# A change to a kernel

A Trainium2 kernel in Tile for eight cores. Each change is traced through the code before it is run; then its result is given, and at the end why.

## The inputs

From the reference program:

~~~python
kernel_name = 'mk_adj_resnorm_d2_adj_512_681569'
~~~

The reference program's inputs, by name, type and shape, before any split over the cores:

~~~text
x: bfloat16 [4096, 512]
adj: bfloat16 [4096, 4096]
L0_gnn_Wq: bfloat16 [512, 512]
L0_gnn_bq: bfloat16 [512]
L0_gnn_Wk: bfloat16 [512, 512]
L0_gnn_bk: bfloat16 [512]
L0_gnn_Wv: bfloat16 [512, 512]
L0_gnn_bv: bfloat16 [512]
L1_gnn_W: bfloat16 [8, 512, 64]
L1_gnn_b: bfloat16 [8, 64]
L1_gnn_a_self: bfloat16 [8, 64]
L1_gnn_a_neigh: bfloat16 [8, 64]
~~~

## The kernel

This version passes the check below.

~~~python
import math
from concourse import bass, mybir
from concourse.libnrt import PhysicalAddress, logical_to_physical_core_id
from concourse.replica_groups import get_dma_mask_from_physical
GROUPS = [list(range(8))]
ACT = mybir.ActivationFunctionType
ALU = mybir.AluOpType
AX = mybir.AxisListType
BF = mybir.dt.bfloat16
F32 = mybir.dt.float32
N, D, H, HD = 4096, 512, 8, 64
P = 128
ROWS = N // 8
NT = ROWS // P
DC = D // P
MT = N // P
XT = 64
LN_EPS = 1e-5
THR = 1.15 * 1024 * (2.0**25 / 1e10) ** 2
def input_shard_spec():
    return {"adj": (("core_a", "core_b", "hbm"), None)}
def kernel(tc, ins, outs):
    nc = tc.nc
    x, adj, out = ins["x"], ins["adj"], outs[0]
    wq, bq, wk = ins["L0_gnn_Wq"], ins["L0_gnn_bq"], ins["L0_gnn_Wk"]
    wv, bv = ins["L0_gnn_Wv"], ins["L0_gnn_bv"]
    w1, b1 = ins["L1_gnn_W"], ins["L1_gnn_b"]
    a_self, a_neigh = ins["L1_gnn_a_self"], ins["L1_gnn_a_neigh"]
    from contextlib import ExitStack
    with ExitStack() as es:
        pool = lambda **k: es.enter_context(tc.tile_pool(**k))
        const = pool(name="const", bufs=1)
        big = pool(name="big", bufs=1)
        work = pool(name="work", bufs=2)
        small = pool(name="small", bufs=4)
        man = lambda *e: tc.manual_schedule(engines=set(e))
        PE, AC, DV, SP, PL = (
            mybir.EngineType.PE, mybir.EngineType.Activation, mybir.EngineType.DVE, mybir.EngineType.SP, mybir.EngineType.Pool,
        )
        ones = const.tile([P, D], BF, name="ones")
        nc.vector.memset(ones[:], 1.0)
        ident_f = const.tile([P, P], F32, name="ident_f")
        nc.gpsimd.memset(ident_f[:], 1.0)
        nc.gpsimd.affine_select(
            out=ident_f[:], in_=ident_f[:], pattern=[[-1, P]], compare_op=ALU.is_equal,
            fill=0.0, base=0, channel_multiplier=1,
        )
        ident = const.tile([P, P], BF, name="ident")
        nc.vector.tensor_copy(ident[:], ident_f[:])
        mhalf = const.tile([P, 1], F32, name="mhalf")
        nc.gpsimd.memset(mhalf[:], -0.5)
        upper_f = const.tile([P, P], F32, name="upper_f")
        nc.gpsimd.memset(upper_f[:], 1.0)
        nc.gpsimd.affine_select(
            out=upper_f[:], in_=upper_f[:], pattern=[[1, P]], compare_op=ALU.is_gt,
            fill=0.0, base=0, channel_multiplier=-1,
        )
        upper = const.tile([P, P], BF, name="upper")
        nc.vector.tensor_copy(upper[:], upper_f[:])
        iota8 = const.tile([P, 8], F32, name="iota8")
        nc.gpsimd.iota(iota8[:], [[1, 8]], base=0, channel_multiplier=0, allow_small_or_imprecise_dtypes=True)
        iota_row = const.tile([P, P], BF, name="iota_row")
        nc.gpsimd.iota(iota_row[:], [[1, P]], base=0, channel_multiplier=0, allow_small_or_imprecise_dtypes=True)
        A = [None] * NT
        x_own = const.tile([P, NT, D], BF, name="x_own")
        wqk = big.tile([P, 2, DC, D], BF, name="wqk", tag="A", bufs=4)
        for t in range(3):
            A[t] = big.tile([P, N], BF, name=f"A{t}", tag="A", bufs=4)
        bqc = const.tile([P, DC], BF, name="bqc")
        bvb = const.tile([P, D], BF, name="bvb")
        b1b = const.tile([P, D], BF, name="b1b")
        a_b = const.tile([P, 2, D], BF, name="a_b")
        wvn = work.tile([P, DC, D], BF, name="wvn", tag="s2", bufs=6)
        w1s = const.tile([P, DC, H, HD], BF, name="w1s")
        pid = nc.scalar.partition_id()
        after = lambda i, on: tc.add_manual_dep(
            i.ins, on.ins.name, mybir.DependencyInfo(mybir.DependencyClass.Sync, mybir.DependencyReason.DATA),
            reason="leave the DMA queues to the broadcasts",
        )
        with man(SP, AC):
            for c in range(DC):
                nc.sync.dma_start(out=wqk[:, 0, c], in_=wq[c * P : (c + 1) * P, :])
                nc.sync.dma_start(out=wqk[:, 1, c], in_=wk[c * P : (c + 1) * P, :])
            nc.scalar.dma_start(
                out=x_own[:], in_=x[bass.ds(pid * ROWS, ROWS), :].rearrange("(t p) d -> p t d", p=P)
            )
            with nc.allow_non_contiguous_dma(reason="tiny bias column load"):
                nc.gpsimd.dma_start(out=bqc[:], in_=bq[:].rearrange("(c p) -> p c", p=P))
            nc.sync.dma_start(out=wvn[:], in_=wv[:, :].rearrange("(c p) d -> p c d", p=P))
            nc.sync.dma_start(out=A[0][:], in_=adj[0:P, :])
            nc.gpsimd.dma_start(out=bvb[:], in_=bv[:].rearrange("(a d) -> a d", a=1).partition_broadcast(P))
        dram = pool(name="dram", bufs=1, space=bass.MemoryType.DRAM)
        F_dram = dram.tile([N, D], BF, name="F_dram")
        F_slot = F_dram[:, :].rearrange("(t r p) f -> t r p f", t=NT, p=P)
        ps_t = es.enter_context(tc.tile_pool(name="ps_t", bufs=2, space=bass.MemoryType.PSUM))
        ps_a = es.enter_context(tc.tile_pool(name="ps_a", bufs=2, space=bass.MemoryType.PSUM))
        x_ownT = const.tile([P, NT, DC, P], BF, name="x_ownT")
        V_own = big.tile([P, NT, D], BF, name="V_own", tag="own")
        G = work.tile([P, DC, D], BF, name="G", tag="s2", bufs=6)
        xT = big.tile([P, NT, 8, DC * P], BF, name="xT", tag="xT")
        V = big.tile([P, NT, 8, D], BF, name="V", tag="V")
        HS = 0.5 / math.sqrt(D)
        qb = const.tile([P, DC], F32, name="qb")
        qT = const.tile([P, DC, ROWS], BF, name="qT")
        wvT = big.tile([P, DC, D], BF, name="wvT", tag="wvT")
        act_copy, dve_copy = nc.scalar.copy, nc.vector.tensor_copy
        def transpose_wv():
            for h2 in range(2):
                pt = ps_t.tile([P, 2, 512], BF, name="ptx", tag="tr")
                for j in range(2):
                    for a in range(4):
                        nc.tensor.transpose(
                            pt[:, j, a * P : (a + 1) * P], wvn[:, a, (2 * h2 + j) * P : (2 * h2 + j + 1) * P], ident[:],
                        )
                [act_copy, dve_copy][h2](wvT[:, 2 * h2 : 2 * h2 + 2, :], pt[:])
        def make_V(t):
            ps = ps_a.tile([P, D], F32, name="psv", tag="acc")
            for c in range(DC):
                nc.tensor.matmul(ps[:], lhsT=x_ownT[:, t, c, :], rhs=wvT[:, c, :], start=c == 0, stop=c == DC - 1)
            nc.vector.tensor_tensor(V_own[:, t, :], ps[:], bvb[:], ALU.add)
            inc = cc.remote_dma_broadcast_einops(V[:, t], V_own[:, t], remote_sem=vs[t], repeat="R p f -> S p R f")
            cc.wait_inc(vs[t], inc, acquire=[V[:, t]])
        post_marker = []
        s2, p_, nmax, mxs, sums_ = {}, {}, {}, {}, {}
        def s_quarter(t, q, ps_s):
            if q == 0:
                mxs[t] = small.tile([P, 4], F32, name="mx", tag="mx")
                s2[t] = []
            ps = ps_s.tile([P, 8, P], F32, name="pss", tag="s")
            for j in range(2):
                for dc in range(DC):
                    nc.tensor.matmul(
                        ps[:, 4 * j : 4 * j + 4, :], lhsT=qT[:, dc, t * P : (t + 1) * P],
                        rhs=xT[:, q, 4 * j : 4 * j + 4, dc * P : (dc + 1) * P], start=dc == 0, stop=dc == DC - 1,
                    )
            sq = work.tile([P, 8, P], F32, name="sq", tag="s2", bufs=6)
            last = nc.vector.tensor_tensor_reduce(
                out=sq[:], in0=ps[:], in1=A[t][:].rearrange("p (r t j) -> p t r j", t=NT, j=P)[:, q], scale=2.0,
                scalar=-3.0e38, op0=ALU.add, op1=ALU.max, accum_out=mxs[t][:, q : q + 1],
            )
            s2[t].append(sq)
            post_marker.append(last)
            if q == 3:
                nm = small.tile([P, 1], F32, name="nm", tag="nm")
                nc.vector.tensor_reduce(nm[:], mxs[t][:], AX.X, ALU.max, negate=True)
                nmax[t] = nm
        def exp_q(t, q):
            if q == 0:
                sums_[t] = small.tile([P, 4], F32, name="sums", tag="sums")
                p_[t] = []
            p = work.tile([P, 8, P], BF, name="p", tag="p", bufs=8)
            nc.scalar.activation(
                p[:], s2[t][q][:], ACT.Exp, bias=nmax[t][:], scale=1.0, accum_out=sums_[t][:, q : q + 1]
            )
            p_[t].append(p)
        pT_, av_ = {}, {}
        def pt_q(t, q):
            pt = ps_t.tile([P, 8, P], BF, name="ptp", tag="tr")
            for a in range(8):
                nc.tensor.transpose(pt[:, a, :], p_[t][q][:, a, :], ident[:])
            pT = work.tile([P, 8, P], BF, name="pT", tag="pT", bufs=4)
            nc.scalar.copy(pT[:], pt[:])
            pT_[t, q] = pT
        def av_q(t, q):
            if q == 0:
                av_[t] = ps_a.tile([P, D], F32, name="av", tag="acc")
            for a in range(8):
                nc.tensor.matmul(
                    av_[t][:], lhsT=pT_[t, q][:, a, :], rhs=V[:, q, a, :],
                    start=q == 0 and a == 0, stop=q == 3 and a == 7,
                )
        halves = const.tile([P, 2, 8], BF, name="halves")
        vals = const.tile([P, NT, 8], F32, name="vals")
        idx = const.tile([P, NT, 8], mybir.dt.uint32, name="idx")
        rows = const.tile([P, NT, 8], mybir.dt.uint32, name="rows")
        tie = const.tile([P, NT, 8], F32, name="tie")
        cnt = const.tile([P, NT], F32, name="cnt")
        ext = const.tile([P, 2, NT], BF, name="ext")
        base = const.tile([P, NT], F32, name="base")
        pos = const.tile([P, NT, 8], F32, name="pos")
        hl_i = const.tile([P, NT, 8, 2], mybir.dt.uint32, name="hl_i")
        hl = const.tile([P, NT, 8, 2], BF, name="hl")
        KX = 4
        nsq = const.tile([P, DC, 2, H], F32, name="nsq")
        wr = const.tile([P, DC, 2, H, HD // 4], BF, name="wr")
        nsb = const.tile([P, H], BF, name="nsb")
        fl = const.tile([P, 2], BF, name="fl")
        gd = const.tile([P, 4, NT], F32, name="gd")
        okc = const.tile([P, 4], F32, name="okc")
        bad_i = const.tile([P, 1], mybir.dt.int32, name="bad_i")
        def bound_part(c):
            wa = work.tile([P, 2, H, HD], BF, name="wa", tag="w")
            nc.gpsimd.tensor_tensor(
                wa[:], w1s[:, c : c + 1].to_broadcast([P, 2, H, HD]),
                a_b[:].rearrange("p k (h d) -> p k h d", h=H), ALU.mult,
            )
            n = HD // 2
            nc.gpsimd.tensor_tensor(wa[:, :, :, :n], wa[:, :, :, :n], wa[:, :, :, n:], ALU.add)
            n = HD // 4
            nc.gpsimd.tensor_tensor(wr[:, c], wa[:, :, :, :n], wa[:, :, :, n : 2 * n], ALU.add)
        def bound_sum():
            ns = small.tile([P, H], F32, name="ns", tag="ns")
            nc.vector.tensor_reduce(nsq[:], wr[:], AX.X, ALU.add)
            nc.vector.tensor_tensor(nsq[:], nsq[:], nsq[:], ALU.mult)
            nc.vector.tensor_reduce(ns[:], nsq[:].rearrange("p c k h -> p h c k"), AX.XY, ALU.add)
            nc.vector.tensor_copy(nsb[:], ns[:])
        def bound_mm():
            nc.tensor.matmul(psx[:, 6 : 6 + H], lhsT=ones[:, :P], rhs=nsb[:], start=True, stop=True)
        def bound_fin():
            nc.vector.tensor_reduce(okc[:, 0:1], psx[:, 6 : 6 + H], AX.X, ALU.max)
            nc.vector.tensor_scalar(okc[:, 1:2], okc[:, 0:1], THR, None, ALU.mult)
        def check_rows():
            am = vals[:, :, 0]
            nc.vector.tensor_scalar(gd[:, 0], am, -1.0, None, ALU.add)
            nc.vector.tensor_tensor(gd[:, 0], gd[:, 0], gd[:, 0], ALU.mult)
            nc.vector.tensor_scalar(gd[:, 0], gd[:, 0], okc[:, 1:2], None, ALU.is_ge)
            nc.vector.tensor_scalar(gd[:, 1], am, 2.0**-10, None, ALU.is_ge)
            nc.vector.tensor_scalar(gd[:, 2], am, 1e20, None, ALU.is_le)
            nc.vector.tensor_scalar(gd[:, 3], tie[:, :, KX + 1], 0.0, None, ALU.is_equal)
            for k in range(1, 4):
                nc.vector.tensor_tensor(gd[:, 0], gd[:, 0], gd[:, k], ALU.mult)
            for k in (2, 1):
                nc.vector.tensor_tensor(gd[:, 0, :k], gd[:, 0, :k], gd[:, 0, k : 2 * k], ALU.add)
            nc.vector.tensor_copy(fl[:, 0:1], gd[:, 0, 0:1])
            nc.vector.tensor_tensor(fl[:, 1:2], ext[:, 0, NT - 1 :], ext[:, 1, NT - 1 :], ALU.add)
        def check_fin():
            nc.tensor.matmul(psx[:, 14:16], lhsT=ones[:, :P], rhs=fl[:], start=True, stop=True)
            nc.vector.tensor_scalar(okc[:, 1:2], psx[:, 14:15], ROWS - 0.5, None, ALU.is_ge)
            nc.vector.tensor_scalar(okc[:, 2:3], psx[:, 15:16], XT + 0.5, None, ALU.is_le)
            nc.vector.tensor_scalar(okc[:, 3:4], okc[:, 0:1], 800.0, None, ALU.is_le)
            nc.vector.tensor_tensor(okc[:, 1:2], okc[:, 1:2], okc[:, 2:3], ALU.mult)
            nc.vector.tensor_tensor(okc[:, 1:2], okc[:, 1:2], okc[:, 3:4], ALU.mult)
            nc.vector.tensor_scalar(bad_i[:], okc[:, 1:2], -1.0, 1.0, ALU.mult, ALU.add)
        def prep_max(t):
            nc.vector.max(vals[:, t], A[t][:])
            tie_count(t)
        def prep_idx(t):
            nc.vector.max_index(idx[:, t], vals[:, t], A[t][:])
        def tie_count(t):
            nc.vector.tensor_scalar(tie[:, t], vals[:, t], vals[:, t, 0:1], None, ALU.is_equal)
            nc.vector.tensor_reduce(cnt[:, t : t + 1], tie[:, t], AX.X, ALU.add)
        def tie_split():
            nc.vector.tensor_scalar(rows[:], idx[:], 9, 7, ALU.logical_shift_right, ALU.logical_shift_left)
            nc.vector.tensor_scalar(hl_i[:, :, :, 0], idx[:], 384, 3, ALU.bitwise_and, ALU.logical_shift_left)
            nc.vector.scalar_tensor_tensor(hl_i[:, :, :, 1], idx[:], 127, rows[:], ALU.bitwise_and, ALU.bitwise_or)
            nc.vector.tensor_tensor(rows[:], hl_i[:, :, :, 0], hl_i[:, :, :, 1], ALU.bitwise_or)
            nc.vector.tensor_scalar(hl_i[:, :, :, 0], rows[:], 6, None, ALU.logical_shift_right)
            nc.vector.tensor_scalar(hl_i[:, :, :, 1], rows[:], 63, None, ALU.bitwise_and)
            nc.gpsimd.tensor_copy(hl[:], hl_i[:])
        def tie_ext(t0, t1):
            nc.gpsimd.tensor_scalar(ext[:, 0, t0:t1], cnt[:, t0:t1], -1.0, None, ALU.add)
            if t0 == 0:
                nc.gpsimd.memset(ext[:, 1, 0:1], 0.0)
            for t in range(max(1, t0), t1):
                nc.gpsimd.tensor_tensor(ext[:, 1, t : t + 1], ext[:, 1, t - 1 : t], ext[:, 0, t - 1 : t], ALU.add)
        def tie_prefix(t0, t1):
            nc.tensor.matmul(psx[:, 2 + t0 : 2 + t1], lhsT=upper[:], rhs=ext[:, 0, t0:t1], start=True, stop=False)
            nc.tensor.matmul(psx[:, 2 + t0 : 2 + t1], lhsT=ones[:, :P], rhs=ext[:, 1, t0:t1], start=False, stop=True)
        def tie_base(t0, t1):
            nc.vector.tensor_copy(base[:, t0:t1], psx[:, 2 + t0 : 2 + t1])
        def tie_onehot(t):
            nc.gpsimd.tensor_scalar(pos[:, t], iota8[:], base[:, t : t + 1], None, ALU.add)
            nc.gpsimd.tensor_tensor(pos[:, t], pos[:, t], tie[:, t], ALU.mult)
            nc.gpsimd.tensor_scalar(pos[:, t], pos[:, t], -1.0, None, ALU.add)
            for k in range(1, KX + 1):
                nc.gpsimd.tensor_scalar(oh_all[:, t, k - 1], iota_row[:], pos[:, t, k : k + 1], None, ALU.is_equal)
        def tie_mm(t):
            for k in range(1, KX + 1):
                nc.tensor.matmul(
                    psx[:, 0:2], lhsT=oh_all[:, t, k - 1], rhs=hl[:, t, k], start=t == 0 and k == 1, stop=t == NT - 1 and k == KX,
                )
                nc.tensor.matmul(
                    pss[:, t * P : (t + 1) * P], lhsT=oh_all[:, t, k - 1], rhs=ident[:], start=k == 1, stop=k == KX,
                )
        S = const.tile([P, ROWS], BF, name="S")
        xi_f = const.tile([P, 2], F32, name="xi_f")
        xi_g = const.tile([P, 1], F32, name="xi_g")
        xi = const.tile([P, 1], mybir.dt.uint32, name="xi")
        def tie_fin():
            nc.vector.tensor_copy(xi_f[:], psx[:, 0:2])
            nc.vector.scalar_tensor_tensor(xi_g[:], xi_f[:, 0:1], 64.0, xi_f[:, 1:2], ALU.mult, ALU.add)
            nc.vector.tensor_copy(xi[:], xi_g[:])
        post = {}
        cx1, epsc = [], []
        rs_ = {}
        def post_0(t):
            ssum = small.tile([P, 1], F32, name="ssum", tag="ssum")
            nc.vector.tensor_reduce(ssum[:], sums_[t][:], AX.X, ALU.add)
            rs = small.tile([P, 1], F32, name="rs", tag="rs")
            nc.vector.reciprocal(rs[:], ssum[:])
            rs_[t] = rs
        def post_1(t):
            rs = rs_[t]
            h = work.tile([P, D], F32, name="h", tag="h")
            hs = small.tile([P, 1], F32, name="hs", tag="hs")
            nc.vector.scalar_tensor_tensor(
                h[:], av_[t][:], rs[:], x_own[:, t, :], ALU.mult, ALU.add, accum_out=hs[:]
            )
            mean = small.tile([P, 1], F32, name="mean", tag="mean")
            nc.vector.tensor_scalar(mean[:], hs[:], -1.0 / D, None, ALU.mult)
            hc = work.tile([P, D], BF, name="hc", tag="hc")
            if t < NT - 1:
                nc.scalar.activation(hc[:], h[:], ACT.Identity, bias=mean[:], scale=1.0)
            else:
                for k in range(2):
                    cols = slice(k * D // 2, (k + 1) * D // 2)
                    nc.vector.tensor_scalar(hc[:, cols], h[:, cols], mean[:], None, ALU.add)
            st = small.tile([P, 6], F32, name="st", tag="st")
            nc.vector.bn_stats(st[:], h[:])
            mv = small.tile([P, 2], F32, name="mv", tag="mv")
            nc.vector.bn_aggr(mv[:], st[:])
            ve = small.tile([P, 1], F32, name="ve", tag="ve")
            nc.vector.tensor_scalar(ve[:], mv[:, 1:2], LN_EPS, None, ALU.add)
            rstd = small.tile([P, 1], F32, name="rstd", tag="rstd")
            nc.gpsimd.tensor_tensor(rstd[:], ve[:], mhalf[:], ALU.pow)
            post[t] = h, hc, mv, rstd
        def post_2(t):
            h, hc, mv, rstd = post[t]
            pt = ps_t.tile([P, DC, P], BF, name="ptx1", tag="tr")
            for c in range(DC):
                nc.tensor.transpose(pt[:, c, :], hc[:, c * P : (c + 1) * P], ident[:])
            hT = work.tile([P, DC, P], BF, name="hT", tag="hT")
            nc.scalar.copy(hT[:], pt[:])
            post[t] += (hT,)
        def post_3(t):
            h, hc, mv, rstd, hT = post[t]
            halves = 2 if t == NT - 1 else 1
            n = D // halves
            for k in range(halves):
                cols = slice(k * n, (k + 1) * n)
                fp = (ps_t if k else ps_a).tile([P, n], F32, name="fp", tag="tr" if k else "acc")
                for c in range(DC):
                    nc.tensor.matmul(
                        fp[:], lhsT=hT[:, c, :], rhs=w1s[:, c].rearrange("p h d -> p (h d)")[:, cols],
                        start=c == 0, stop=c == DC - 1,
                    )
                f = f_own[:, t, cols]
                nc.vector.scalar_tensor_tensor(f, fp[:], rstd[:], b1b[:, cols], ALU.mult, ALU.add)
            inc = cc.remote_dma_broadcast_einops(
                F_slot[t], f_own[:, t], remote_sem=fs[t], repeat="R p f -> S R p f"
            )
            cc.wait_inc(fs[t], inc, acquire=[F_slot[t]])
        def post_4(t):
            h, hc, mv, rstd, hT = post[t]
            rc = small.tile([P, 1], F32, name="rc", tag="rc")
            nc.vector.tensor_tensor(rc[:], rstd[:], cnt[:, t : t + 1], ALU.mult)
            c1 = work.tile([P, D], F32, name="c1", tag="c1", bufs=4)
            nc.vector.tensor_scalar(c1[:], h[:], mv[:, 0:1], rc[:], ALU.subtract, ALU.mult)
            ep = small.tile([P, 1], F32, name="ep", tag="ep")
            nc.vector.tensor_scalar(ep[:], cnt[:, t : t + 1], cnt[:, t : t + 1], LN_EPS, ALU.mult, ALU.mult)
            cx1.append(c1)
            epsc.append(ep)
        def attend(t, fill, before3=None):
            for q in range(4):
                if q < 3:
                    pt_q(t, q + 1)
                elif before3:
                    before3()
                av_q(t, q)
                for f in fill[q]:
                    f()
        with tc.collective(
            replica_groups=GROUPS, shared_outs=[xT[:], V[:], F_dram[:]], sems=3 * NT
        ) as cc, man(PE, AC, DV, SP, PL):
            sems = list(cc.sems)
            xs, vs, fs = sems[0:NT], sems[NT : 2 * NT], sems[2 * NT :]
            ps_s_cm = tc.tile_pool(name="ps_s", bufs=2, space=bass.MemoryType.PSUM)
            ps_s = ps_s_cm.__enter__()
            gps = [ps_s.tile([P, 2, D], F32, name="psg", tag="s") for _ in range(2)]
            def g_mm(oc):
                for dc in range(DC):
                    nc.tensor.matmul(
                        gps[dc // 2][:, dc % 2], lhsT=wqk[:, 0, oc, dc * P : (dc + 1) * P], rhs=wqk[:, 1, oc, :],
                        start=oc == 0, stop=oc == DC - 1,
                    )
            def keep_warm(n):
                ps = ps_a.tile([P, D], F32, name="warm", tag="acc")
                for _ in range(n):
                    nc.tensor.matmul(ps[:], lhsT=ones[:, :P], rhs=ones[:], start=True, stop=True)
            keep_warm(6)
            g_mm(0)
            for h2 in range(2):
                pt = ps_t.tile([P, 2, DC, P], BF, name="pto", tag="tr")
                for j in range(2):
                    for c in range(DC):
                        nc.tensor.transpose(pt[:, j, c, :], x_own[:, 2 * h2 + j, c * P : (c + 1) * P], ident[:])
                last = [act_copy, dve_copy][h2](x_ownT[:, 2 * h2 : 2 * h2 + 2], pt[:])
                for t in range(2 * h2, 2 * h2 + 2):
                    inc = cc.remote_dma_broadcast_einops(
                        xT[:, t], x_ownT[:, t].rearrange("p c j -> p (c j)"), remote_sem=xs[t],
                        repeat="R p f -> S p R f",
                    )
                    cc.wait_inc(xs[t], inc, acquire=[xT[:, t]])
            for oc in range(1, DC):
                g_mm(oc)
            act_copy(G[:, 0:2, :], gps[0][:])
            last = dve_copy(G[:, 2:4, :], gps[1][:])
            after(nc.sync.dma_start(out=A[1][:], in_=adj[P : 2 * P, :]), last)
            psb = ps_a.tile([P, DC], F32, name="psb", tag="acc")
            for dc in range(DC):
                for oc in range(DC):
                    nc.tensor.matmul(
                        psb[:, dc : dc + 1], lhsT=wqk[:, 1, oc, dc * P : (dc + 1) * P], rhs=bqc[:, oc : oc + 1],
                        start=oc == 0, stop=oc == DC - 1,
                    )
            nc.vector.tensor_scalar(qb[:], psb[:], HS, None, ALU.mult)
            for dc in range(DC):
                ps = ps_a.tile([P, NT, P], F32, name="psq", tag="acc")
                for kc in range(DC):
                    nc.tensor.matmul(
                        ps[:], lhsT=G[:, kc, dc * P : (dc + 1) * P], rhs=x_ownT[:, :, kc, :],
                        start=kc == 0, stop=kc == DC - 1,
                    )
                nc.vector.tensor_scalar(
                    qT[:, dc, :].rearrange("p (t j) -> p t j", t=NT), ps[:], HS, qb[:, dc : dc + 1], ALU.mult, ALU.add
                )
            transpose_wv()
            for q in range(4):
                s_quarter(0, q, ps_s)
                make_V(q)
                if q % 2 == 0:
                    nc.vector.max(halves[:, q // 2], A[0][:, q * (N // 4) : (q + 2) * (N // 4)])
            nc.vector.max(vals[:, 0], halves[:].rearrange("p a b -> p (a b)"))
            tie_count(0)
            f_own = big.tile([P, NT, D], BF, name="f_own", tag="own")
            oh_all = big.tile([P, NT, KX, P], BF, name="oh_all", tag="wvT")
            for q in range(4):
                s_quarter(1, q, ps_s)
                exp_q(0, q)
                if q == 1:
                    prep_idx(0)
                    after(nc.sync.dma_start(out=A[2][:], in_=adj[2 * P : 3 * P, :]), post_marker[-1])
                    for dst, src in [(b1b[:], b1), (a_b[:, 0], a_self), (a_b[:, 1], a_neigh)]:
                        nc.sync.dma_start(
                            out=dst, in_=src[:, :].rearrange("(a h) d -> a (h d)", a=1).partition_broadcast(P)
                        )
                    for c in range(DC):
                        nc.sync.dma_start(out=w1s[:, c], in_=w1[:, c * P : (c + 1) * P, :].rearrange("h p d -> p h d"))
                    A[3] = big.tile([P, N], BF, name="A3", tag="A", bufs=4)
                    nc.sync.dma_start(out=A[3][:], in_=adj[3 * P : 4 * P, :])
                if q == 2:
                    pt_q(0, 0)
            for t in range(2):
                prep_max(t + 1)
                prep_idx(t + 1)
                attend(t, [[lambda q=q: exp_q(t + 1, q)] for q in range(4)])
                post_0(t)
                s_quarter(t + 2, 0, ps_s)
                post_1(t)
                if t == 0:
                    bound_part(0)
                    bound_part(1)
                s_quarter(t + 2, 1, ps_s)
                s_quarter(t + 2, 2, ps_s)
                post_2(t)
                pt_q(t + 1, 0)
                s_quarter(t + 2, 3, ps_s)
                post_3(t)
                post_4(t)
                if t == 0:
                    bound_part(2)
                    bound_part(3)
                else:
                    bound_sum()
            ps_s_cm.__exit__(None, None, None)
            ps_s2 = es.enter_context(tc.tile_pool(name="ps_s2", bufs=1, space=bass.MemoryType.PSUM))
            psx = ps_s2.tile([P, 16], F32, name="psx")
            pss = ps_s2.tile([P, ROWS], F32, name="pss2")
            tie_ext(0, 3)
            prep_max(3)
            attend(2, [
                [lambda: exp_q(3, 0)],
                [
                    lambda: exp_q(3, 1), bound_mm, lambda: tie_prefix(0, 3), lambda: tie_base(0, 3), bound_fin,
                    lambda: prep_idx(3), lambda: tie_onehot(0), lambda: tie_ext(3, 4), lambda: tie_onehot(1),
                ],
                [lambda: exp_q(3, 2)],
                [lambda: exp_q(3, 3)],
            ], before3=lambda: pt_q(3, 0))
            post_0(2)
            attend(3, [
                [lambda: post_1(2), lambda: tie_prefix(3, 4)],
                [lambda: post_2(2), lambda: tie_base(3, 4), tie_split, check_rows, lambda: tie_onehot(2)],
                [lambda: post_3(2), lambda: post_4(2), lambda: post_0(3), lambda: tie_onehot(3), check_fin],
                [],
            ])
            post_1(3)
            tie_mm(0)
            tie_mm(1)
            post_2(3)
            tie_mm(2)
            post_3(3)
            tie_mm(3)
            tie_fin()
            nc.vector.tensor_copy(S[:], pss[:])
            post_4(3)
        def rank_phys(arm, rank):
            return logical_to_physical_core_id(arm.logical - arm.logical % 8 + rank, arm.node_id_4)
        PIECES = [(0, 0, P // 2), (0, P // 2, P), (1, 0, P), (2, 0, P), (3, 0, P)]
        STORED = {0: [], 1: [0, 1], 2: [2], 3: [3, 4]}
        def funnel(cc, sems, t, o):
            for arm in tc.SwitchCoreId([mybir.EngineType.Pool, mybir.EngineType.SP], n=128):
                me = arm.logical % 8
                root = rank_phys(arm, 0)
                masks = [get_dma_mask_from_physical(rank_phys(arm, r), root) for r in range(8)]
                if me == 0:
                    total = sum(bin(m).count("1") for m in masks[1:])
                    if t == 0:
                        cc.wait_entry_barrier(synchronizes=[o_all[:]])
                    nc.sync.dma_start(out=out_v[t][:, 0], in_=o[:])
                    for k in STORED[t]:
                        pt, lo, hi = PIECES[k]
                        cc.wait_inc(sems[k], total, acquire=[o_all[lo:hi, pt]])
                        nc.sync.dma_start(out=out_v[pt][lo:hi, 1:8], in_=o_all[lo:hi, pt, 1:8])
                else:
                    pa = PhysicalAddress.from_phys(root, node_id=arm.node_id_4)
                    for k, (pt, lo, hi) in enumerate(PIECES):
                        if pt == t:
                            cc.remote_dma(
                                o_all[lo:hi, pt, me], o[lo:hi], remote_sem=sems[k], pid=pa.pnc, routing_id=pa.rid,
                                dma_engine_mask=masks[me],
                            )
        G0 = [work.tile([P, D], BF, name=f"G0_{t}", tag="pT", bufs=4) for t in range(NT)]
        GX = const.tile([P, D], BF, name="GX")
        for dst, ix in [(GX[:XT], xi[:XT, 0:1]), *[(G0[t][:], rows[:, t, 0:1]) for t in range(NT)]]:
            nc.gpsimd.indirect_dma_start(
                out=dst, out_offset=None, in_=F_dram[:, :],
                in_offset=bass.IndirectOffsetOnAxis(ap=ix, axis=0),
            )
        bad = nc.values_load(bad_i[0:1, 0:1], min_val=0, max_val=1)
        with tc.If(bad > 0):
            F_all = big.tile([P, MT, D], BF, name="F_all", tag="V")
            for t in range(NT):
                nc.sync.dma_start(
                    out=F_all[:].rearrange("p (r t) f -> p t r f", t=NT)[:, t], in_=F_slot[t].rearrange("r p f -> p r f")
                )
            dots = lambda ap: ap.rearrange("p (h d) -> p h d", h=H)
            def dot_heads(dst, src, k):
                pr = work.tile([P, H, HD], F32, name="pr", tag="w")
                nc.vector.tensor_tensor(pr[:], dots(src), dots(a_b[:, k]), ALU.mult)
                nc.vector.tensor_reduce(dst, pr[:], AX.X, ALU.add)
            cb = small.tile([P, 2, H], F32, name="cb", tag="cb", bufs=1)
            e_s = small.tile([P, NT, H], F32, name="e_s", tag="e_s", bufs=1)
            e_n = const.tile([P, MT, H], F32, name="e_n")
            for k in range(2):
                dot_heads(cb[:, k], b1b[:], k)
            for t in range(NT):
                dot_heads(e_s[:, t], f_own[:, t], 0)
                nc.vector.tensor_tensor(e_s[:, t], e_s[:, t], cb[:, 0], ALU.subtract)
            for a in range(MT):
                dot_heads(e_n[:, a], F_all[:, a], 1)
                nc.vector.tensor_tensor(e_n[:, a], e_n[:, a], cb[:, 1], ALU.subtract)
            e_dram = dram.tile([MT * H, P], F32, name="e_dram")
            pe = ps_t.tile([P, 2, P], F32, name="pe", tag="tr")
            for k in range(2):
                nc.tensor.transpose(pe[:, k], e_n[:, 16 * k : 16 * k + 16].rearrange("p a h -> p (a h)"), ident_f[:])
            eT = work.tile([P, 2, P], F32, name="eT", tag="w")
            nc.vector.tensor_copy(eT[:], pe[:])
            nc.sync.dma_start(out=e_dram[:, :].rearrange("(k q) p -> q k p", k=2), in_=eT[:])
            e_hm = e_dram[:, :].rearrange("(a h) p -> h a p", h=H)
            for t in range(NT):
                att = work.tile([P, D], F32, name="att", tag="w")
                with tc.For_i(0, H, 1) as h:
                    mx = small.tile([P, 4], F32, name="mxf", tag="mx")
                    zs = []
                    for q in range(4):
                        e = work.tile([P, 8, P], F32, name="e", tag="s2", bufs=6)
                        nc.sync.dma_start(
                            out=e[:],
                            in_=e_hm[bass.ds(h, 1), 8 * q : 8 * q + 8, :].rearrange("h a p -> (h a) p").partition_broadcast(P),
                        )
                        z = work.tile([P, 8 * P], F32, name="z", tag="s2", bufs=6)
                        nc.vector.tensor_scalar(
                            z[:], e[:].rearrange("p a j -> p (a j)"), e_s[:, t, bass.ds(h, 1)], None, ALU.add
                        )
                        nc.vector.scalar_tensor_tensor(z[:], z[:], 0.2, z[:], ALU.mult, ALU.max)
                        m = e[:].rearrange("p a j -> p (a j)")
                        nc.vector.tensor_scalar(m, A[t][:, q * 1024 : (q + 1) * 1024], -1.0, 1.0, ALU.mult, ALU.add)
                        nc.vector.tensor_scalar(m, m, -1e10, None, ALU.mult)
                        nc.vector.tensor_tensor(z[:], z[:], m, ALU.add)
                        nc.vector.tensor_reduce(mx[:, q : q + 1], z[:], AX.X, ALU.max)
                        zs.append(z)
                    nm = small.tile([P, 1], F32, name="nmf", tag="nm")
                    nc.vector.tensor_reduce(nm[:], mx[:], AX.X, ALU.max, negate=True)
                    sm = small.tile([P, 4], F32, name="smf", tag="sums")
                    av = ps_a.tile([P, HD], F32, name="avf", tag="acc")
                    for q in range(4):
                        p = work.tile([P, 8, P], BF, name="pf", tag="p", bufs=8)
                        nc.scalar.activation(
                            p[:], zs[q][:].rearrange("p (a j) -> p a j", a=8), ACT.Exp, bias=nm[:], scale=1.0,
                            accum_out=sm[:, q : q + 1],
                        )
                        pt = ps_t.tile([P, 8, P], BF, name="ptf", tag="tr")
                        for a in range(8):
                            nc.tensor.transpose(pt[:, a, :], p[:, a, :], ident[:])
                        pT = work.tile([P, 8, P], BF, name="pTf", tag="p", bufs=8)
                        nc.scalar.copy(pT[:], pt[:])
                        for a in range(8):
                            nc.tensor.matmul(
                                av[:], lhsT=pT[:, a, :], rhs=F_all[:, 8 * q + a, bass.ds(h * HD, HD)],
                                start=q == 0 and a == 0, stop=q == 3 and a == 7,
                            )
                    rs = small.tile([P, 1], F32, name="rsf", tag="rs")
                    nc.vector.tensor_reduce(rs[:], sm[:], AX.X, ALU.add)
                    nc.vector.reciprocal(rs[:], rs[:])
                    nc.vector.tensor_scalar(att[:, bass.ds(h * HD, HD)], av[:], rs[:], 0.0, ALU.mult, ALU.max)
                rc = small.tile([P, 1], F32, name="rcf", tag="rc")
                nc.vector.reciprocal(rc[:], cnt[:, t : t + 1])
                nc.vector.scalar_tensor_tensor(cx1[t][:], cx1[t][:], rc[:], att[:], ALU.mult, ALU.add)
                nc.vector.memset(epsc[t][:], LN_EPS)
                nc.vector.memset(G0[t][:], 0.0)
            nc.vector.memset(S[:], 0.0)
        o_all = big.tile([P, NT, 8, D], BF, name="o_all", tag="xT")
        out_v = out[:, :].rearrange("(r t p) f -> t p r f", t=NT, p=P)
        with tc.collective(replica_groups=GROUPS, shared_outs=[o_all[:]], sems=len(PIECES)) as cc:
            os_ = list(cc.sems)
            accs = [(ps_a if t % 2 else ps_t).tile([P, D], F32, name=f"l{t}", tag="acc" if t % 2 else "tr") for t in range(NT)]
            for t in range(NT):
                nc.tensor.matmul(accs[t][:], lhsT=S[:XT, t * P : (t + 1) * P], rhs=GX[:XT], start=True, stop=False)
                nc.tensor.matmul(accs[t][:], lhsT=ident[:], rhs=G0[t][:], start=False, stop=True)
            wn, stat = {}, {}
            def norm_1(t):
                wn[t] = work.tile([P, D], F32, name="w", tag="w")
                nc.vector.scalar_tensor_tensor(wn[t][:], accs[t][:], 0.0, cx1[t][:], ALU.max, ALU.add)
            def norm_2(t):
                st = small.tile([P, 6], F32, name="st", tag="st")
                nc.vector.bn_stats(st[:], wn[t][:])
                mv = small.tile([P, 2], F32, name="mv", tag="mv")
                nc.vector.bn_aggr(mv[:], st[:])
                ve = small.tile([P, 1], F32, name="ve", tag="ve")
                nc.vector.tensor_tensor(ve[:], mv[:, 1:2], epsc[t][:], ALU.add)
                rstd = small.tile([P, 1], F32, name="rstd", tag="rstd")
                nc.gpsimd.tensor_tensor(rstd[:], ve[:], mhalf[:], ALU.pow)
                stat[t] = mv, rstd
            def norm_3(t):
                mv, rstd = stat[t]
                o = work.tile([P, D], BF, name="o", tag="o", bufs=4)
                nc.vector.tensor_scalar(o[:], wn[t][:], mv[:, 0:1], rstd[:], ALU.subtract, ALU.mult)
                funnel(cc, os_, t, o)
            with man(DV):
                norm_1(0)
                norm_2(0)
                for t in range(NT):
                    if t + 1 < NT:
                        norm_1(t + 1)
                    norm_3(t)
                    if t + 1 < NT:
                        norm_2(t + 1)
~~~

## The check

Each version is built for the chip and then run in the instruction-level simulator with its race detector on. The run must end, and the outputs must be finite and agree with the reference within bounds. A version can fail by a data race, a semaphore race, a deadlock, NaN or inf, wrong values, a read of memory that it has not written, or a refusal by the build. The simulator fills memory that was never written with NaN and refuses most reads of bytes that still belong to an earlier tile. Tile gives a tile its slot at its first write; tiles of one tag take their slots in the order in which the code first writes them, while other ready work may be reordered; a deadlock over slots is found when the kernel is built.

## Change 1, to the kernel above

~~~diff
--- before.py
+++ after.py
@@ -14,11 +14,16 @@
 NT = ROWS // P
 DC = D // P
 MT = N // P
+GW = 2 * P + 2
 XT = 64
 LN_EPS = 1e-5
 THR = 1.15 * 1024 * (2.0**25 / 1e10) ** 2
 def input_shard_spec():
-    return {"adj": (("core_a", "core_b", "hbm"), None)}
+    cores = ("core_a", "core_b", "hbm")
+    return {
+        "adj": (cores, None), "x": (cores, None),
+        "L0_gnn_Wq": (None, cores[2:]), "L0_gnn_Wk": (None, cores[:2]),
+    }
 def kernel(tc, ins, outs):
     nc = tc.nc
     x, adj, out = ins["x"], ins["adj"], outs[0]
@@ -63,7 +68,8 @@
         nc.gpsimd.iota(iota_row[:], [[1, P]], base=0, channel_multiplier=0, allow_small_or_imprecise_dtypes=True)
         A = [None] * NT
         x_own = const.tile([P, NT, D], BF, name="x_own")
-        wqk = big.tile([P, 2, DC, D], BF, name="wqk", tag="A", bufs=4)
+        wqs = big.tile([P, DC, 2 * P], BF, name="wqs", tag="A", bufs=4)
+        wks = const.tile([P, DC, P], BF, name="wks")
         for t in range(3):
             A[t] = big.tile([P, N], BF, name=f"A{t}", tag="A", bufs=4)
         bqc = const.tile([P, DC], BF, name="bqc")
@@ -72,22 +78,20 @@
         a_b = const.tile([P, 2, D], BF, name="a_b")
         wvn = work.tile([P, DC, D], BF, name="wvn", tag="s2", bufs=6)
         w1s = const.tile([P, DC, H, HD], BF, name="w1s")
-        pid = nc.scalar.partition_id()
         after = lambda i, on: tc.add_manual_dep(
             i.ins, on.ins.name, mybir.DependencyInfo(mybir.DependencyClass.Sync, mybir.DependencyReason.DATA),
             reason="leave the DMA queues to the broadcasts",
         )
         with man(SP, AC):
-            for c in range(DC):
-                nc.sync.dma_start(out=wqk[:, 0, c], in_=wq[c * P : (c + 1) * P, :])
-                nc.sync.dma_start(out=wqk[:, 1, c], in_=wk[c * P : (c + 1) * P, :])
-            nc.scalar.dma_start(
-                out=x_own[:], in_=x[bass.ds(pid * ROWS, ROWS), :].rearrange("(t p) d -> p t d", p=P)
-            )
+            nc.sync.dma_start(out=wks[:], in_=wk[:, :].rearrange("(c p) d -> p c d", p=P))
+            for c in range(0, DC, 2):
+                nc.sync.dma_start(
+                    out=wqs[:, c : c + 2], in_=wq[c * P : (c + 2) * P, :].rearrange("(c p) d -> p c d", p=P)
+                )
+            nc.sync.dma_start(out=x_own[:], in_=x[:, :].rearrange("(t p) d -> p t d", p=P))
             with nc.allow_non_contiguous_dma(reason="tiny bias column load"):
                 nc.gpsimd.dma_start(out=bqc[:], in_=bq[:].rearrange("(c p) -> p c", p=P))
             nc.sync.dma_start(out=wvn[:], in_=wv[:, :].rearrange("(c p) d -> p c d", p=P))
-            nc.sync.dma_start(out=A[0][:], in_=adj[0:P, :])
             nc.gpsimd.dma_start(out=bvb[:], in_=bv[:].rearrange("(a d) -> a d", a=1).partition_broadcast(P))
         dram = pool(name="dram", bufs=1, space=bass.MemoryType.DRAM)
         F_dram = dram.tile([N, D], BF, name="F_dram")
@@ -96,7 +100,9 @@
         ps_a = es.enter_context(tc.tile_pool(name="ps_a", bufs=2, space=bass.MemoryType.PSUM))
         x_ownT = const.tile([P, NT, DC, P], BF, name="x_ownT")
         V_own = big.tile([P, NT, D], BF, name="V_own", tag="own")
-        G = work.tile([P, DC, D], BF, name="G", tag="s2", bufs=6)
+        G_own = const.tile([P, GW], BF, name="G_own")
+        nc.gpsimd.memset(G_own[:], 0.0)
+        G_all = work.tile([P, 8, GW], BF, name="G_all", tag="s2", bufs=6)
         xT = big.tile([P, NT, 8, DC * P], BF, name="xT", tag="xT")
         V = big.tile([P, NT, 8, D], BF, name="V", tag="V")
         HS = 0.5 / math.sqrt(D)
@@ -117,7 +123,9 @@
             ps = ps_a.tile([P, D], F32, name="psv", tag="acc")
             for c in range(DC):
                 nc.tensor.matmul(ps[:], lhsT=x_ownT[:, t, c, :], rhs=wvT[:, c, :], start=c == 0, stop=c == DC - 1)
-            nc.vector.tensor_tensor(V_own[:, t, :], ps[:], bvb[:], ALU.add)
+            vf = work.tile([P, D], F32, name="vf", tag="w")
+            nc.scalar.copy(vf[:], ps[:])
+            nc.gpsimd.tensor_tensor(V_own[:, t, :], vf[:], bvb[:], ALU.add)
             inc = cc.remote_dma_broadcast_einops(V[:, t], V_own[:, t], remote_sem=vs[t], repeat="R p f -> S p R f")
             cc.wait_inc(vs[t], inc, acquire=[V[:, t]])
         post_marker = []
@@ -360,64 +368,70 @@
                 for f in fill[q]:
                     f()
         with tc.collective(
-            replica_groups=GROUPS, shared_outs=[xT[:], V[:], F_dram[:]], sems=3 * NT
+            replica_groups=GROUPS, shared_outs=[xT[:], V[:], F_dram[:], G_all[:]], sems=3 * NT + 1
         ) as cc, man(PE, AC, DV, SP, PL):
             sems = list(cc.sems)
-            xs, vs, fs = sems[0:NT], sems[NT : 2 * NT], sems[2 * NT :]
+            xs, vs, fs, gs = sems[0:NT], sems[NT : 2 * NT], sems[2 * NT : 3 * NT], sems[3 * NT]
             ps_s_cm = tc.tile_pool(name="ps_s", bufs=2, space=bass.MemoryType.PSUM)
             ps_s = ps_s_cm.__enter__()
-            gps = [ps_s.tile([P, 2, D], F32, name="psg", tag="s") for _ in range(2)]
-            def g_mm(oc):
-                for dc in range(DC):
-                    nc.tensor.matmul(
-                        gps[dc // 2][:, dc % 2], lhsT=wqk[:, 0, oc, dc * P : (dc + 1) * P], rhs=wqk[:, 1, oc, :],
-                        start=oc == 0, stop=oc == DC - 1,
-                    )
             def keep_warm(n):
                 ps = ps_a.tile([P, D], F32, name="warm", tag="acc")
                 for _ in range(n):
                     nc.tensor.matmul(ps[:], lhsT=ones[:, :P], rhs=ones[:], start=True, stop=True)
             keep_warm(6)
-            g_mm(0)
+            psg = ps_a.tile([P, GW], F32, name="psg", tag="acc")
+            for k in range(2):
+                for c in range(DC):
+                    nc.tensor.matmul(
+                        psg[:, k * P : (k + 1) * P], lhsT=wqs[:, c, k * P : (k + 1) * P], rhs=wks[:, c, :],
+                        start=c == 0, stop=c == DC - 1,
+                    )
+            for c in range(DC):
+                nc.tensor.matmul(
+                    psg[:, 2 * P : 2 * P + 1], lhsT=wks[:, c, :], rhs=bqc[:, c : c + 1], start=c == 0, stop=c == DC - 1,
+                )
+            nc.vector.tensor_copy(G_own[:, : GW - 1], psg[:, : GW - 1])
+            inc = cc.remote_dma_broadcast_einops(G_all[:], G_own[:], remote_sem=gs, repeat="R p f -> S p R f")
+            cc.wait_inc(gs, inc, acquire=[G_all[:]])
+            def send_xT(t):
+                inc = cc.remote_dma_broadcast_einops(
+                    xT[:, t], x_ownT[:, t].rearrange("p c j -> p (c j)"), remote_sem=xs[t],
+                    repeat="R p f -> S p R f",
+                )
+                cc.wait_inc(xs[t], inc, acquire=[xT[:, t]])
+                return inc
             for h2 in range(2):
                 pt = ps_t.tile([P, 2, DC, P], BF, name="pto", tag="tr")
                 for j in range(2):
                     for c in range(DC):
                         nc.tensor.transpose(pt[:, j, c, :], x_own[:, 2 * h2 + j, c * P : (c + 1) * P], ident[:])
                 last = [act_copy, dve_copy][h2](x_ownT[:, 2 * h2 : 2 * h2 + 2], pt[:])
-                for t in range(2 * h2, 2 * h2 + 2):
-                    inc = cc.remote_dma_broadcast_einops(
-                        xT[:, t], x_ownT[:, t].rearrange("p c j -> p (c j)"), remote_sem=xs[t],
-                        repeat="R p f -> S p R f",
-                    )
-                    cc.wait_inc(xs[t], inc, acquire=[xT[:, t]])
-            for oc in range(1, DC):
-                g_mm(oc)
-            act_copy(G[:, 0:2, :], gps[0][:])
-            last = dve_copy(G[:, 2:4, :], gps[1][:])
-            after(nc.sync.dma_start(out=A[1][:], in_=adj[P : 2 * P, :]), last)
-            psb = ps_a.tile([P, DC], F32, name="psb", tag="acc")
-            for dc in range(DC):
-                for oc in range(DC):
-                    nc.tensor.matmul(
-                        psb[:, dc : dc + 1], lhsT=wqk[:, 1, oc, dc * P : (dc + 1) * P], rhs=bqc[:, oc : oc + 1],
-                        start=oc == 0, stop=oc == DC - 1,
-                    )
-            nc.vector.tensor_scalar(qb[:], psb[:], HS, None, ALU.mult)
+                if h2 == 0:
+                    send_xT(0)
+                    send_xT(1)
+                else:
+                    after(nc.sync.dma_start(out=A[0][:], in_=adj[0:P, :]), last)
+            transpose_wv()
+            nc.vector.tensor_scalar(
+                qb[:], G_all[:].rearrange("p (c k) f -> p k c f", k=2)[:, 0, :, 2 * P], HS, None, ALU.mult
+            )
             for dc in range(DC):
                 ps = ps_a.tile([P, NT, P], F32, name="psq", tag="acc")
                 for kc in range(DC):
                     nc.tensor.matmul(
-                        ps[:], lhsT=G[:, kc, dc * P : (dc + 1) * P], rhs=x_ownT[:, :, kc, :],
+                        ps[:], lhsT=G_all[:, 2 * dc + kc // 2, kc % 2 * P : (kc % 2 + 1) * P], rhs=x_ownT[:, :, kc, :],
                         start=kc == 0, stop=kc == DC - 1,
                     )
-                nc.vector.tensor_scalar(
+                last = nc.vector.tensor_scalar(
                     qT[:, dc, :].rearrange("p (t j) -> p t j", t=NT), ps[:], HS, qb[:, dc : dc + 1], ALU.mult, ALU.add
                 )
-            transpose_wv()
+                if dc == 0:
+                    send_xT(2)
+                    send_xT(3)
+            after(nc.sync.dma_start(out=A[1][:], in_=adj[P : 2 * P, :]), last)
             for q in range(4):
+                make_V(q)
                 s_quarter(0, q, ps_s)
-                make_V(q)
                 if q % 2 == 0:
                     nc.vector.max(halves[:, q // 2], A[0][:, q * (N // 4) : (q + 2) * (N // 4)])
             nc.vector.max(vals[:, 0], halves[:].rearrange("p a b -> p (a b)"))
~~~

### Trace

1. The hunks in order.
 - Constants: `GW = 2 * P + 2` is 258. `input_shard_spec` also shards `x` over the three axes, `L0_gnn_Wq` columns over `hbm` and `L0_gnn_Wk` columns over `core_a, core_b`.
 - Tiles: `wqk` (tag "A") becomes `wqs` (tag "A") and `wks` (const, own slot).
 - Loads: `pid` is gone; three kinds of weight and x loads on `nc.sync`; the `A[0]` load moves.
 - `G` (tag "s2") becomes `G_own` (const, with a memset) and `G_all` `[P, 8, GW]` (tag "s2", bufs 6).
 - `make_V`: a new `vf` (tag "w"), a ScalarE copy and a GpSimd add.
 - Collective: `G_all[:]` in `shared_outs`, 13 semaphores; `psg`, a broadcast of `G_own`, `send_xT`, `qb` and `qT` from `G_all`, reordered `transpose_wv`, `make_V`, `A[0]` and `A[1]` loads.

2. Shards. Does each shape fit its load? The passing code pairs row shard `pid` of `adj` with x rows `pid * ROWS`, so the order core_a, core_b, hbm is the rank. With three axes of two, Wq is `[512, 256]`, chunk pair r % 2, and Wk is `[512, 128]`, chunk r // 2. `wks` takes `[P, 4, 128]`; `wqs[:, c : c + 2]` takes `[P, 2, 256]` for c = 0 and 2; x is `[512, 512]` into `[P, 4, 512]`. All match, the axis sizes being taken from the tile shapes.

3. G indices. Old `G[p, kc, j]` is the sum over o of Wq[o, kc*P+p] * Wk[o, j]. On rank r, `psg[:, k * P : (k + 1) * P]` holds the block kc = 2*(r%2)+k, dc = r//2. The read `G_all[:, 2 * dc + kc // 2, kc % 2 * P : ...]`: dc=0, kc=0 gives rank 0, k=0; dc=1, kc=2 gives rank 3, k=0, which is block (2, 1); dc=3, kc=3 gives rank 7, k=1, block (3, 3). These agree. Bias: column 256 on rank r is chunk r//2, and `[:, 0, :, 2 * P]` picks ranks 0, 2, 4, 6, chunks 0 to 3. Right.

4. PSUM groups. Do the three groups in `psg` clear one another? The tile is 258 * 4 = 1032 bytes, in one bank. The Trainium skill's PSUM page says a start clears bits over the bank and keeps the data. Group k=0 ends at c=3 before k=1 starts, and the bias group is last; no open group loses its bits. Banks: ps_t 2, ps_a 2, ps_s two tiles of 4096 bytes, 4 banks; 8 in all.

5. Is column 257 of `G_own` written before the broadcast? `nc.gpsimd.memset(G_own[:], 0.0)` covers all 258 columns, then `tensor_copy` writes 0 to 256, and Tile orders the two over the overlap. The broadcast reads only written bytes.

6. `make_V` operands. `nc.scalar.copy(vf[:], ps[:])` reads PSUM on ScalarE; the GpSimd add reads `vf` and `bvb`, both SBUF. Legal. Tag "w" has two slots; `vf` q=2 waits for the add of q=0, which depends on nothing later. `wa` follows once the four are read. No cycle.

7. Slots of tag "s2": first writes are `wvn`, `G_all`, then `sq` 0 to 3 of t=0, filling six. `sq` of t=1, q=0 takes `wvn`'s slot, last read by `transpose_wv()`, which comes earlier; q=1 takes `G_all`'s, last read by the `qT` matmuls, also earlier. Tag "A": `wqs`, A0, A1, A2, then A3 in the slot of `wqs`, read last in `psg`. No cycle.

8. Semaphores. `xs` is 0..3, `vs` 4..7, `fs` now `sems[2 * NT : 3 * NT]`, 8..11, `gs` 12. Each has one broadcast and one `wait_inc`. `send_xT(2)` after dc=0 reads `x_ownT[:, 2]`, written by h2=1. Disjoint and ordered.

9. Space. New const slots and a larger "s2" slot: is there room? Slots are padded to 32 bytes. Passing code, const, bytes per partition: ones, identities, mhalf, uppers, iotas 2880; x_own 4096; bqc, bvb, b1b, a_b, w1s 8224; x_ownT, qb, qT 8224; halves, vals, idx, rows, tie 544; cnt, ext, base 96; pos, hl_i, hl, nsq, wr 2816; nsb, fl, gd, okc, bad_i 192; S, xi tiles, GX, e_n 3168. Sum 30240.

10. big: A 4 * 8192 = 32768; own 4096; xT 32768; V 32768; wvT 4096. Sum 106496. work: s2 6 * 4096 = 24576; p 16384; pT 8192; w 4096; h 4096; hc 2048; hT 2048; c1 8192; o 4096. Sum 73728. small: fourteen tags of 4 * 32 = 1792, cb 64, e_s 128. Sum 1984. Total 212448.

11. The Trainium skill's SBUF page gives 224 KiB active less 16 KiB of descriptor scratch, about 208 KiB, or 212992 bytes. The passing code fits with 544 bytes free, consistent with that figure.

12. The change. `wks`: 4 * 128 * 2 = 1024. `G_own`: 516, padded to 544. `G_all`: 8 * 258 * 2 = 4128, already a multiple of 32, against 4096, so six slots grow by 32 each, 192. `vf` is 2048 in a 2048 slot, no growth. Removed: `wqk` was 8192 in a tag "A" slot that the A tiles still size; `G` was 4096 in "s2", still sized by `sq`. Nothing is given back. Growth 1760; total 214208, which is 1216 bytes over 212992.

13. Could a pool share these bytes? `const`, `big`, `work` and `small` all stay open in one `ExitStack` to the kernel's end, and each const tile has its own tag with bufs 1. `wks` and `G_own` therefore hold separate slots throughout. No line frees the 1216 bytes.

14. Weighing. The arithmetic of the distributed G, the semaphores, the slot order and the engine operands all close. The space sum does not: it is independent of schedule and is met at build, before anything runs. What remains open is the exact limit, since the page says "about 208 KiB". The forecast is a refusal for lack of SBUF space.

Verdict before the run: the build refuses it (chance of passing: 22 in 100).

### Result

The version was refused by the build.

~~~text
ValueError: Not enough space for pool "small" with 1.9375 kb per partition, max_allocated=0 in MemoryType.SB. There was 0.59375 kb per partition left
Pool allocated at kernel.py:52
~~~

## Trying a fix

Steps 12 and 13 found it: pool "small" needs 1.9375 kb, step 10's 1984 bytes, and 0.59375 kb, 608 bytes, is left. It is 1376 bytes short; moving `wks` (1024) and `G_own` (544) from `const` into "c1" slots, idle until `post_4`, frees 1568.

~~~diff
--- before.py
+++ after.py
@@ -70,5 +70,5 @@
         x_own = const.tile([P, NT, D], BF, name="x_own")
         wqs = big.tile([P, DC, 2 * P], BF, name="wqs", tag="A", bufs=4)
-        wks = const.tile([P, DC, P], BF, name="wks")
+        wks = work.tile([P, DC, P], BF, name="wks", tag="c1", bufs=4)
         for t in range(3):
             A[t] = big.tile([P, N], BF, name=f"A{t}", tag="A", bufs=4)
@@ -101,5 +101,5 @@
         x_ownT = const.tile([P, NT, DC, P], BF, name="x_ownT")
         V_own = big.tile([P, NT, D], BF, name="V_own", tag="own")
-        G_own = const.tile([P, GW], BF, name="G_own")
+        G_own = work.tile([P, GW], BF, name="G_own", tag="c1", bufs=4)
         nc.gpsimd.memset(G_own[:], 0.0)
         G_all = work.tile([P, 8, GW], BF, name="G_all", tag="s2", bufs=6)
~~~

Both tiles fit a 2048-byte "c1" slot, so the total falls by 1568 against 1376 missing, leaving 192. The c1 tiles of t=2 and 3 reuse slots whose last readers are the `psg` matmuls and the `G_own` broadcast, both far earlier; `V_own` and `f_own` already share a slot after a broadcast. The risk left is a fault the refusal hid, such as reuse of the `G_all` slot inside the collective or the assumed shard order. Chance of passing: 77 in 100.

The patched version passed the check.

The run confirms that 1568 bytes are enough and that both tiles may share "c1"; the patched version was not run on a chip. The patch cures the fault for the check and keeps the whole change. Two c1 tiles now also depend on the early readers; "The c1 tiles of t=2 and 3" is not settled by a printed line. Tag "pT", with 2048-byte slots, is another place. Neither hunk was run alone, though by the arithmetic neither suffices.

## Why change 1 failed

All SBUF pools open at the same time share one per-partition budget, and a tag takes its largest padded tile times its bufs; both rules come from Tile. A removed tile gives bytes back only where it alone sized its tag. Before the change the short-lived weights and G were protected by this: `wqk` sat in a slot that the `A` tiles size and `G` in one that `sq` sizes, which left 384 bytes beyond what `small` takes.

On a chip. The build refuses this version, so no program exists and nothing reaches a chip.

The trace in hindsight. The forecast was right. Step 12 decided it: "Growth 1760" and its parts hold, and so does step 10's 1984 for `small`.

Step 11's "544 bytes free" is false: the message gives 608 + 1760 - 1984 = 384. Step 12's "1216 bytes over" is right only against 212992; the real shortfall is 1984 - 608 = 1376, and step 13's "1216 bytes" is low by the same 160. The 160 bytes between come from taking 212992 as the exact limit; no printed line says where they go.

Step 2 took the axis order and sizes from the passing code and the tile shapes. The patched version passes with the sharding, the `G_all` indices, the semaphores and the send order unchanged, which settles those doubts for the check. The doubt of step 14 about the exact limit does not matter to the verdict, since the message itself shows the shortfall.

To carry over. When a change adds tiles to a nearly full SBUF, add what each tag's padded slot grows by, times its bufs (for a new tag, the whole slot), and count a removed tile as freed space only if it alone sized its tag's slots. A short-lived tile can instead take a tag whose slots are already as large, if one of them is free while the tile lives.
